# A change to a kernel

A Trainium2 kernel in raw Bass. Each change is traced through the code before it is run; then its result is given, and at the end why.

## The inputs

From the reference program:

~~~python
kernel_name = 'mk_adaln_d1_jaxref_r4_bd6188'
_drawn_inputs = setup_inputs
def setup_inputs(seed: int=0):
    np.random.seed(seed)
    _w = jnp.asarray
    def _L0_attn_setup():
        import jax, jax.numpy as jnp
        import numpy as np
        D_MODEL = 256
        N_HEADS = 16
        SEQ_LEN = 512
        BATCH = 4
        D_HEAD = D_MODEL // N_HEADS
        key = jax.random.key(seed)
        ks = jax.random.split(key, 5)
        s = 1.0 / np.sqrt(D_MODEL)
        x = jax.random.normal(ks[0], (BATCH, SEQ_LEN, D_MODEL), dtype=jnp.float32)
        W_qkv = jax.random.uniform(ks[1], (3 * D_MODEL, D_MODEL), jnp.float32, -s, s)
        b_qkv = jax.random.uniform(ks[2], (3 * D_MODEL,), jnp.float32, -s, s)
        W_o = jax.random.uniform(ks[3], (D_MODEL, D_MODEL), jnp.float32, -s, s)
        b_o = jax.random.uniform(ks[4], (D_MODEL,), jnp.float32, -s, s)
        return {'x': x, 'W_qkv': W_qkv, 'b_qkv': b_qkv, 'W_o': W_o, 'b_o': b_o}
    _L0_attn_in = _L0_attn_setup()
    def _L0_ffn_setup():
        import jax, jax.numpy as jnp
        import numpy as np
        D_MODEL, D_FF, N_EXPERTS, TOP_K = (256, 512, 8, 2)
        B, S = (2, 512)
        key = jax.random.key(seed)
        k1, k2, k3, k4 = jax.random.split(key, 4)
        scale = 0.02
        return {'x': jax.random.normal(k1, (B, S, D_MODEL), dtype=jnp.float32), 'gate_w': jax.random.normal(k2, (D_MODEL, N_EXPERTS), dtype=jnp.float32) * scale, 'w1': jax.random.normal(k3, (N_EXPERTS, D_MODEL, D_FF), dtype=jnp.float32) * scale, 'w2': jax.random.normal(k4, (N_EXPERTS, D_FF, D_MODEL), dtype=jnp.float32) * scale}
    _L0_ffn_in = _L0_ffn_setup()
    _L0_c = _w((lambda *s: np.random.randn(*s).astype(np.float32) * 0.05)(4, 256))
    _L0_wmod = _w((lambda *s: np.random.randn(*s).astype(np.float32) * 0.05)(256, 6 * 256) * 256 ** (-0.5))
    _d = {'L0_attn_x': _L0_attn_in['x'], 'L0_attn_W_qkv': _L0_attn_in['W_qkv'], 'L0_attn_b_qkv': _L0_attn_in['b_qkv'], 'L0_attn_W_o': _L0_attn_in['W_o'], 'L0_attn_b_o': _L0_attn_in['b_o'], 'L0_ffn_gate_w': _L0_ffn_in['gate_w'], 'L0_ffn_w1': _L0_ffn_in['w1'], 'L0_ffn_w2': _L0_ffn_in['w2'], 'L0_c': _L0_c, 'L0_wmod': _L0_wmod}
    _x0 = _d['L0_attn_x']
    _d['L0_attn_x'] = jax.random.normal(jax.random.fold_in(jax.random.key(seed), 1), (4, 1024, 256), dtype=_x0.dtype)
    del _x0
    return _d
def setup_inputs(seed=0):
    import zlib
    import numpy as np
    out = dict(_drawn_inputs(seed))
    spreads = {}
    factors = {'L0_attn_W_qkv': 7.467,
     'L0_attn_b_qkv': 8.0,
     'L0_attn_W_o': 5.903,
     'L0_attn_b_o': 21.513,
     'L0_ffn_gate_w': 4.912,
     'L0_ffn_w1': 4.274,
     'L0_ffn_w2': 4.233,
     'L0_c': 3.062,
     'L0_wmod': 3.011}
    for name, (base, spread) in spreads.items():
        noise = np.random.default_rng([zlib.crc32(name.encode()), seed]).standard_normal(out[name].shape)
        drawn = base * np.exp(spread * noise) if base else spread * noise
        out[name] = jnp.asarray(drawn.astype(out[name].dtype))
    for name, factor in factors.items():
        out[name] = (out[name] * factor).astype(out[name].dtype)
    return out
~~~

## The kernel

This version passes the check below. Parts that the changes do not touch are left out, as marked.

~~~python
import struct
from contextlib import ExitStack
import concourse.bass as bass
from concourse import mybir
F32 = mybir.dt.float32
FR = mybir.dt.float32r
BF16 = mybir.dt.bfloat16
I32 = mybir.dt.int32
U32 = mybir.dt.uint32
ACT = mybir.ActivationFunctionType
ALU = mybir.AluOpType
AX = mybir.AxisListType
B, T, D, H = 4, 1024, 256, 16
NT = T // 128
E, FF = 8, 512
NG = 4 * B
NEG = -1.0e30
EPS = 1e-5
NW = 24
LAG = 3
TWO_MINUS_ONES = struct.unpack("<f", struct.pack("<I", 0xBF80BF80))[0]
WARM = 16
SLOTS = 5
SEGS = ((0, 3), (3, 4))
NF = (B * T * 2 + E * 127) // 128
NA = -(-((B - 1) * T * 2 - E * 127) // 128)
NL = (B - 1) * T * 2 // 128 + E
PAIRS = (6, 16)
RANGE = ((0, NL), (NA, NF))
EMPTY = 128 * (NF - NA)
def maxima_of(tiles):
    blocks = []
    for h in range(4):
        for q in tiles:
            blocks += [(h, q, 0, 4, False), (h, q, 4, q + 1, True)] if q >= 4 else [(h, q, 0, q + 1, True)]
    return blocks
MAXES_0 = maxima_of(range(4)) + maxima_of(range(4, 8))
MAXES_G = maxima_of(range(8))
NM0 = len(maxima_of(range(4)))
NM = len(MAXES_G)
LEAD = 34
CROW = 1.5
AHEAD = (17, 5)
MOD2_AT = -20
NEXT_QK = (-32, -36, -29, -22)
QK_AT = (9, 11, 18.5, 20.5)
SD1_AT, REP2_AT = -9, -5
SCORES = [(f, j, p) for f in range(2) for j in range(4 * f + 4) for p in range(2)]
def maxima(g):
    return MAXES_G if g else MAXES_0
def ahead(g, f):
    return 0 if g else AHEAD[f]
ROWS = [(which, n, part) for which, parts in enumerate(((0, 0, 0, 1, 1, 2), (0, 1, 2, 0, 1, 0)))
        for part in range(3) for n in range(6) if parts[n] == part]
def slot_of(g):
    return (g - (NG - 3)) % 3
def is_cut(n):
    f, j, _ = SCORES[n]
    return j >= 4 * f
def schedule():
    order, at, now = [], {}, [0]
    def run(parts):
        for n, (delay, step) in enumerate(parts):
            if delay and n:
                at.setdefault(now[0] + delay, []).insert(0, [(0, step)] + parts[n + 1:])
                return
            order.append(step)
    def place(w, k, parts):
        at.setdefault(NW * w + k, []).append(parts)
    def stats(b):
        return ([(min(n, 1), ("stat", b, n)) for n in range(NT)]
                + [(0.5, ("rstd", 1, b, n, 2)) for n in range(16)])
    def opening():
        def split(half):
            return [(kind, 0, which, half) for which in range(2) for kind in ("qk", "qk_hi", "qk_lo")]
        stat = [("stat", 0, n) for n in range(NT)]
        first, second = split(0), split(1)
        steps = stat[:4] + [("root", 0, 0), ("norm", 0, 0, 0), ("norm", 0, 0, 1), stat[4], ("mod",), ("clear",), ("tr", 0, 0, 0), ("trd",)]
        steps += stat[5:] + [first[0], ("root", 0, 1), *first[1:3], ("norm", 0, 1, 0), *first[3:], ("norm", 0, 1, 1)]
        steps += [("v", 0, 0), ("v", 0, 1), ("sd", 0, 0), ("rep", 0, 0)]
        steps += [("stat", 1, n) for n in range(NT)] + [("tr", 0, 0, 1), ("tr", 0, 1, 1)] + second
        steps += [("v", 0, 2), ("v", 0, 3), ("sd", 0, 1), ("rep", 0, 1)]
        return steps + [("root", 1, 2)]
    def ln2(b, wait=3, pace=1, rest=0.5, n4=4):
        parts, d = [(0, ("x2", b))], 0
        for n in range(NT):
            parts.append((d, ("stat2", b, n)))
            d = 1 if n % pace == pace - 1 else 0
        parts += [(d if n == 0 else rest if n % (n4 if pace > 1 else 1) == 0 else 0, ("rstd", 2, b, n, 2)) for n in range(16)]
        return parts + [(1 if tp else wait, ("h2", b, tp)) for tp in range(4)] + [(1, ("h2st", b))]
    def recip(u, wait=11):
        return [(0, ("lsum", u)), (wait, ("recip", u)), (1, ("lrec", u)), (1, ("lrep", u))]
    def logits(b, tp, rest=0.5):
        return [(0, ("lgt", b, tp)), (1, ("lg", b, tp)), (rest, ("top", b, tp, 0)), (rest, ("top", b, tp, 1))]
    def route(s, rest, many=1):
        return [(0 if n % many else rest, ("route", s, n)) for n in range(NR)]
    def table(s, at, rest, late):
        steps, places = seg_tiles(s) * 2 // PAIRS[s], []
        for c in range(steps):
            places.append((at + 4 * rest * c, [(rest if n else 0, ("hot", s, c, n)) for n in range(2)]))
            places.append((at + 4 * rest * c + 3 * rest + late, [(0, ("tok", s, c))]))
        places.append((at + 4 * rest * steps + late, [(rest, ("table", s, n)) for n in range(5)]))
        return places
    def combine(n):
        return [(0, ("comb", n)), (0.5, ("out_st", n))]
    def one(*step):
        return [(0, step)]
    nw = NW
# ... lines 109 to 121 left out
        for tp in range(4):
            place((2, 3, 6, 10)[b], 4 + tp if b == 1 else 18 + 1.5 * tp, one("bias", b, tp))
    for u in range(2 * B):
        for n in range(4 if u else 0):
            which, half = n // 2, n % 2
            if u == 1:
                place(0, NEXT_QK[n] - 1, one("qka", u, which, half))
            place(*((0, NEXT_QK[n]) if u == 1 else (2 * u - 3, QK_AT[n])), [(0, ("qk", u, which, half)), (1, ("qk_hi", u, which, half)), (2, ("qk_lo", u, which, half))])
        if u:
            place(*((0, SD1_AT) if u == 1 else (2 * u - 3, 24)), one("sd", u, 2))
        if u < 2 * B - 1:
            place(2 * u + 2, 7, [(0, ("lsum", u)), (4, ("recip", u)), (1, ("lrec", u)), (2, ("lrep", u))])
            place(*((2 * u + 2, 17) if u < 6 else (NG - 1, 6.5)), one("div", u))
    place(1, 12, one("gates"))
    place(0, -3, one("bvb"))
    place(0, 1, one("bvo"))
    place(0, 2, one("boa"))
    for b in range(B - 1):
        for tp, k in enumerate((20, 22, 23, 25)):
            place(4 * b + 4, k, one("out", b, tp))
    for b in range(B - 2):
        place(4 * b + 7, 10, ln2(b))
        for tp in range(4):
            place(4 * b + 8, 9 + 2 * tp, logits(b, tp))
    place(NG - 3, 4, ln2(B - 2, 2, 2))
    for tp in range(4):
        place(NG - 3, 16 + 2 * tp, logits(B - 2, tp))
    place(NG - 2, 0, route(0, 1))
    place(NG - 1, 16, one("weights", 0))
    for k, parts in table(0, 12, 0.5, 2):
        place(NG - 2, k, parts)
    for w, k, e in ((NG - 4, 4, 0), (NG - 3, 4, 3), (NG - 3, 5, 4), (NG - 3, 6, 5), (NG - 3, 7, 6), (NG - 3, 8, 7), (NG - 3, 10, 1),
                    (NG - 2, 4, 2)):
        place(w, k, one("wload", 0, e))
    for n, e in enumerate((0, 3, 4, 5, 6, 7, 1)):
        place(NG - 3, 14 + 3 * n, one("split", e))
# ... lines 158 to 160 left out
        place(NG - 1, 2 + e, one("wload", 1, e))
        if e < 3:
            place(NG - 1, 6 + e, one("wload", 1, 4 + e))
        place(NG - 1, 20 + e, [(0, ("cut", e)), (0.5, ("rest", e))])
    for t in range(3):
        place(NG - 1, 18 + 2 * t, one("xload", t))
    for g in range(NG):
        if g > 1:
            place(*((0, REP2_AT) if g == 2 else (g - 2, 2)), one("rep", g, 2))
        for f, n in ((2, NM),) if g else ((0, NM0), (1, NM)):
            place(g, n // 2 - LEAD - (f == 0), [(0.5 if g and i else 0, ("cmax", g, f, i)) for i in range(f == 0, 6)]
                  + [(CROW if g else 1 if f == 0 else 2, ("crow", g, f))])
        if g == 0:
# ... lines 174 to 210 left out
    at = {}
    def place(k, parts):
        at.setdefault(k, []).append(parts)
    place(0, recip(2 * B - 1, 1))
    place(4, one("div", 2 * B - 1))
    for tp in range(4):
        place(5 + tp, one("out", B - 1, tp))
    place(9, ln2(B - 1, 1, 4, 1, 6))
    for tp in range(4):
        place(15 + tp, logits(B - 1, tp, 0))
    place(20, route(1, 1, 2))
    for k, parts in table(1, 26, 1, 1):
# ... lines 223 to 225 left out
        place(NL + 2.5 + 0.6 * n, one("gat", n))
        place(NL + 4.5 + 0.6 * n, combine(n))
    for n in range(3 * NT, B * NT):
        place(NF + 2, one("gat", n))
        place(NF + 8 + n - 3 * NT, combine(n))
    now[0] = 0
    early = {0: [("rest", 5), ("cut", 6)], 1: [("rest", 6), ("cut", 7), ("rest", 7)]}
    order += [("wload", 1, 7), ("od", NG - 1), ("turnx", 0), ("xload", 3), ("cut", 4), ("turnx", 1), ("xload", 4), ("rest", 4), ("cut", 5)]
    for t in range(NF + 12 + NT):
        now[0] = t
        if 0 <= t - 3 < NF:
            order.append(("ystore", t - 3))
        if t < NF:
            order.append(("up", t))
        if t + 2 < NF:
            order.append(("turnx", t + 2))
        if t + 5 < NF:
            order.append(("xload", t + 5))
        if 0 <= t - 1 < NF:
            order.append(("turnh", t - 1))
        order += early.get(t, [])
        if 0 <= t - 2 < NF:
            order.append(("down", t - 2))
        while at and min(at) <= (t if t < NF + 11 + NT else max(at)):
            now[0] = min(at)
            while at[now[0]]:
                run(at[now[0]].pop(0))
            del at[now[0]]
    return order
def seg_tiles(s):
    return (SEGS[s][1] - SEGS[s][0]) * NT
ROUTE = ((5, 1, 3, 3, 2, 4, 2, 4, 4, 4, 5), (5, 1, 4, 4, 4, 5, 2, 4, 4, 5, 6))
NR = len(ROUTE[0])
RING = 10
def gat_ring(n):
    return n % RING if n < 3 * NT else RING + n - 3 * NT
SIGNALS = {
# ... lines 263 to 325 left out
FIRST = {"c0": 16, "gbb": 16 * B, "wm0": 16, "wm1": 16, "ld_xa": 16, "ld_x0": 16, "ld_x1": 16, "ld_x2": 16, "ld_x3": 16, "ld_w": 16, "ld_bq": 16, "ld_o": 48, "ld_gw": 16,
         "ld_io": 32, "const": 13, "tok0": 1, "cu0": 7, "neg": 3, "neg_p": 4, "cs": 1, "po0": 1}
PX_READER = {"mod": ("mod", 1), "mod2": ("mod2", 1), "gates": ("gt", 1), "tr": ("hT", 1), "trd": ("mod", 1), "v": ("v", 1), "qk": ("sf", 1),
             "crow": ("ct", 1), "bvo": ("bvo", 1), "out": ("oa", 1), "lgt": ("h2t", 1), "lg": ("lg", 1), "route": ("route", 1), "tok": ("tok", 1)}
EARLY = {("tr", 0, 0, 0): 0, ("trd",): 1, ("qk", 0, 0, 0): 3, ("qk", 0, 1, 0): 4, ("tr", 0, 0, 1): 2, ("tr", 0, 1, 1): 5,
         ("qk", 0, 0, 1): 0, ("qk", 0, 1, 1): 1, ("v", 0, 0): 3, ("v", 0, 1): 4, ("v", 0, 2): 5, ("v", 0, 3): 2}
XN_LAST = {"tr": "px", "gates": "gd", "out": "om", "lg": "px"}
class Signal:
    def __init__(self, sem):
        self.sem, self.n, self.before, self.after = sem, 0, {}, {}
class Lane:
    def __init__(self, eng):
        self.eng, self.seen = eng, {}
    def wait_ge(self, sig, value):
        if value > self.seen.get(sig, 0):
            self.eng.wait_ge(sig.sem, value)
            self.seen[sig] = value
def adaln_block(nc, x, wqkvT, b_qk, b_v, woT, b_o, gate_w, w1, w2, cT, wmod, iota, out):
    ctx = ExitStack()
    def sb(name, shape, dt=F32, c=None):
        return (c or ctx).enter_context(nc.sbuf_tensor(name, shape, dt))
    def ps(name, shape, c=None):
        return (c or ctx).enter_context(nc.psum_tensor(name, shape, F32))
    with ctx:
        ident = sb("ident", [128, 128])
        identb = sb("identb", [128, 128], BF16)
        MT = sb("MT", [128, 128], BF16)
        XB = sb("XB", [128, NT, D])
        G3 = sb("G3", [128, B, 3, D])
        SBB, CBB, GA = [G3[:, :, i, :] for i in range(3)]
        MOD = sb("MOD", [128, 12, B])
        MS = sb("MS", [128, 4, B])
        LG = sb("LG", [128, B * NT, E])
        V8 = sb("V8", [128, B * NT, 8])
        I8 = sb("I8", [128, B * NT, 8], U32)
        IF = sb("IF", [128, B * NT, 2])
        TW = sb("TW", [128, 2, B * NT])
        OH = sb("OH", [128, 2, B * NT, E], BF16)
        OM = sb("OM", [128, B * NT, E], BF16)
        CC = sb("CC", [128, 25, E])
        TI = sb("TI", [128, E], I32)
        TF = sb("TF", [128, 4, E])
        CU = [sb(f"CU{i}", [128, 4 + E]) for i in range(6)]
        RM = sb("RM", [128, E])
        DI = sb("DI", [128, B * NT * 2], I32)
        DF = sb("DF", [128, 2, B * NT * 2])
        TK = sb("TK", [128, 2, NF])
        TM1 = sb("TM1", [128, 2, NF])
        DU = sb("DU", [128, NF - NA])
        TMI = sb("TMI", [128, NF], I32)
        TOK = sb("TOK", [128, NF], U32)
        ROW = sb("ROW", [128, NF], U32)
        TQ = sb("TQ", [1, 2, NF])
        TE = sb("TE", [1, NF], I32)
        IO = sb("IO", [128, 128])
        PI = sb("PI", [128, 1])
        EP = sb("EP", [128, 1])
        LOW = sb("LOW", [128, 128], BF16)
        ONE = sb("ONE", [128, 128], BF16)
        XN = sb("XN", [128, 4, D])
        H2 = XN[:, 0:2, :].rearrange("p a (k n) -> p (a k) n", k=2)
        BNS = sb("BNS", [128, 2, 6])
        MV = sb("MV", [128, B * NT, 2])
        RS = sb("RS", [128, B * NT])
        RT = sb("RT", [128, B * NT])
        VE = sb("VE", [128, B * NT])
        GW = sb("GW", [128, 2, E])
        att = ExitStack()
        XA = sb("XA", [128, (B - 1) * NT, D], F32, att)
        hT = sb("hT", [128, 2, T], F32, att)
        W = sb("W", [128, 2, 768], F32, att)
        SF = sb("SF", [128, 2, 512], F32, att)
        V = [sb("V0", [128, NT, H, 17], F32, att)]
        SP = sb("SP", [128, 3, 2, T], BF16, att)
        ZR = sb("ZR", [3, T], BF16, att)
        QK = sb("QK", [128, 3, 4, 2, T], BF16, att)
        PR = sb("PR", [128, SLOTS, 2, 512], F32, att)
        V.append(sb("V1", [128, NT, H, 17], F32, att))
        OS = sb("OS", [128, 2, T], F32, att)
        JK = sb("JK", [128, 2, 512], BF16, att)
        MK = sb("MK", [128, 512], BF16, att)
        MXA = sb("MXA", [128, 2, 4, 8], F32, att)
        MXF = sb("MXF", [128, 2, 4, 4], F32, att)
        CR = sb("CR", [128, 4, 8], F32, att)
        CP = sb("CP", [128, 3, 4, 8], BF16, att)
        CPH = sb("CPH", [128, 2, 3, 4, 4], BF16, att)
        CT = sb("CT", [96, 2, 128], BF16, att)
        BO = sb("BO", [128, D], F32, att)
        OP = sb("OP", [128, 2, T], F32, att)
        LP = sb("LP", [128, T], F32, att)
        LC = LP[:, 0:64]
        BVB = LP[:, 0:256].rearrange("p (c n) -> p c n", c=2)
        WO = sb("WO", [128, 2, D], F32, att)
        BQ = sb("BQ", [128, 4], F32, att)
        BV = sb("BV", [128, 2], F32, att)
        CS = sb("CS", [128, 2, B], F32, att)
        TM = sb("TM", [128, 2, D], F32, att)
        GBO = TM[:, 0, :]
# ... lines 424 to 428 left out
        HOTS = [[sb("OLO0", [128, 2, PAIRS[0], 128], BF16, hot), sb("OHI0", [128, 2, PAIRS[0], NL], BF16, hot),
                 sb("OHX0", [128, 2, PAIRS[0], 2, NL], BF16, hot)]]
        hot.close()
        ffn = ExitStack()
        W1S = sb("W1S", [128, E, 2, 2, FF], FR, ffn)
        W1H, W1L = W1S[:, :, 0, :, :], W1S[:, :, 1, :, :]
        W2S = sb("W2S", [128, E, 2, 4, D], FR, ffn)
        W2H, W2L = W2S[:, :, 0, :, :], W2S[:, :, 1, :, :]
        XT = sb("XT", [128, 2, 2, 2, 128], FR, ffn)
        HS = sb("HS", [128, 2, FF], F32, ffn)
        HT = sb("HT", [128, 2, 2, 4, 128], FR, ffn)
        YO = sb("YO", [128, 4, D], F32, ffn)
        sb("PAD1", [128, D], F32, ffn)
        XL = sb("XL", [128, 3, D], F32, ffn)
        GB = sb("GB", [128, B, D], F32, ffn)
        end = ExitStack()
        YG = [sb(f"YG{i}", [128, 2, D], F32, end) for i in range(4)]
        XR = [sb(f"XR{i}", [128, D], F32, end) for i in range(4)]
        G3R = G3[:, :, :, :].rearrange("p b t n -> p (b t) n")
# ... lines 448 to 458 left out
        PX = ps("PX", [128, 512])
        pat = ExitStack()
        PS = [ps(f"PS{i}", [128, 512], pat) for i in range(3)]
        PM = [ps(f"PM{i}", [128, 512], pat) for i in range(3)]
        PO = ps("PO", [128, 512], pat)
        pat.close()
        pff = ExitStack()
        PHT = [ps(f"PHT{i}", [128, 4, 128], pff) for i in range(2)]
        PY = [ps("PY0", [128, 512], pff)]
        PXT = ps("PXT", [128, 4, 128], pff)
        PH = [ps(f"PH{i}", [128, 512], pff) for i in range(2)]
        PY.append(ps("PY1", [128, 512], pff))
        pff.close()
        CD = nc.dram_tensor("CD", [NG, 96, 128], BF16).ap()
        CDH = nc.dram_tensor("CDH", [2, 48, 128], BF16).ap()
        SD = nc.dram_tensor("SD", [2 * B, 3, 2, 128, T], BF16).ap()
        LD = nc.dram_tensor("LD", [2 * B, 8, T], F32).ap()
        GD = nc.dram_tensor("GD", [32, 128], F32).ap()
        X2 = nc.dram_tensor("X2", [B, T, D], F32).ap()
        H2D = nc.dram_tensor("H2D", [B * T, D], F32).ap()
        YT = nc.dram_tensor("YT", [EMPTY + B * T * 2, D], F32).ap()
        LR = nc.dram_tensor("LR", [2 * B, 8, T], F32).ap()
        order = schedule()
        names = dict.fromkeys(n for by in (FIRST, *SIGNALS.values()) for n in by)
        S = {n: Signal(ctx.enter_context(nc.semaphore(f"s_{n}"))) for n in names}
# ... lines 484 to 506 left out
        def after(name, *step):
            return S[name], S[name].after[step]
        def read_done(lane, step):
            if step[:2] == ("qk", 0):
                lane.wait_ge(*after("sub_d", "qk_hi", *step[1:]))
            else:
                name, add = PX_READER[step[0]]
                lane.wait_ge(S[name], S[name].before[step] + add)
        def px_free(lane, step):
            if px_before[step] is not None:
                read_done(lane, px_before[step])
        def turned(lane, b, half):
            if (b, half) == (0, 0):
                lane.wait_ge(*after("hT", "tr", 0, 0, 0))
                lane.wait_ge(*after("mod", "trd"))
            else:
                lane.wait_ge(*after("hT", "tr", b, 1, half))
        def xn_free(lane, step):
            if xn_before[step] is not None:
                name = XN_LAST[xn_before[step][0]]
                lane.wait_ge(*after(name, *xn_before[step]))
        def bank(step):
            return (*PM, *PS, PX)[EARLY.get(step, 6)]
        def bank_free(lane, i):
            read_done(lane, px_seen[i])
        def raw(e):
            if 4 <= e < 6:
                return G3R[:, 4 * (e - 4):4 * (e - 3), :]
            return XN[:, :, :] if e == 6 else W2L[:, e].bitcast(F32)
        def sub_done(lane, key, stage):
            lane.wait_ge(*after("sub_d" if key[0] == 0 else "sub_p", stage, *key))
        def sd_done(lane, u, part, half=2):
            lane.wait_ge(*after(f"sd{part}", "sd", u, half if u else min(half, 1)))
            if u == 0 and part == 0:
                lane.wait_ge(*after("wm0", "sd", 0, 0))
        def xt(n0, n1):
            return XA[:, n0:n1, :] if n0 < (B - 1) * NT else XB[:, n0 - (B - 1) * NT:n1 - (B - 1) * NT, :]
        def x2_tiles(b):
            return X2[b].rearrange("(t p) d -> p t d", p=128)
        def store_wait(lane, tiles):
            for t in range(tiles - 4, tiles):
                lane.wait_ge(*after(f"ys{t % 4}", "ystore", t))
        def yo_done(lane, t):
            lane.wait_ge(*after("yo_d" if t < NL else "yo_a", "down", t))
        def od_wait(lane, g):
            lane.wait_ge(*after(f"od{g % 2}", "od", g))
        def sync_program(eng):
            sp = Lane(eng)
# ... lines 555 to 560 left out
            def copy_row(g, half, which, n, part):
                u, r, r0 = g // 2, slot_of(g), 64 * (g % 2)
                sl = slice(512 * (half == 1), T - 512 * (half == 0))
                eng.dma_start(QK[16 * n:16 * n + 16, r, :, which, sl],
                              SD[u, part, which, r0:r0 + 64, sl].rearrange("(h r) t -> r h t", r=16)
                              ).then_inc(S["rep_a" if half == 0 else f"rep{r}"].sem, 16)
            def store(u, half, part, which):
                for n in ((half,) if half < 2 else (0, 1)):
                    if part == 2:
                        sub_done(sp, (u, which, n), "qk_lo")
                    else:
                        sp.wait_ge(*after(("hi", "mid")[part], ("qk_hi", "qk_lo")[part], u, which, n))
                sl = slice(512 * (half == 1), T - 512 * (half == 0))
                name = "wm0" if (u, half, part, which) == (0, 0, 0, 0) else f"sd{part}"
                eng.dma_start(SD[u, part, which, :, sl], SP[:, part, which, sl]).then_inc(S[name].sem, 16)
# ... lines 576 to 726 left out
        def gpsimd_program(eng):
# ... lines 728 to 731 left out
            def turn(name):
                if newest:
                    po.wait_ge(S[newest[0]], done[newest[0]])
                done[name] += 1
                newest[:] = [name]
# ... lines 737 to 766 left out
            for step in order:
                kind, *a = step
                if kind == "qk_hi" and a[0] > 0:
                    u, which, half = a
                    q = SF[:, ring_sf[u, which, half] % 2, :]
                    po.wait_ge(*after("hi", *step))
                    turn("sub_p")
                    eng.tensor_tensor(q, q, SP[:, 0, which, half * 512:(half + 1) * 512], ALU.subtract).then_inc(S["sub_p"].sem, 1)
                elif kind == "qk_lo" and a[0] > 0:
                    u, which, half = a
                    sl = slice(half * 512, (half + 1) * 512)
                    po.wait_ge(*after("mid", *step))
                    turn("sub_p")
                    eng.tensor_tensor(SP[:, 2, which, sl], SF[:, ring_sf[u, which, half] % 2, :], SP[:, 1, which, sl],
# ... lines 781 to 786 left out
                elif kind == "div" and a[0] != 6:
                    u = a[0]
                    po.wait_ge(*after("lrep", "lrep", u))
                    if 2 * u + 3 < NG:
                        po.wait_ge(*after("cp", "cmax", 2 * u + 3, 2, 5))
                    turn("div_p")
                    eng.tensor_tensor(OP[:, u % 2, :], OP[:, u % 2, :], LP[:, :], ALU.mult).then_inc(S["div_p"].sem, 1)
                elif kind == "out":
                    b, tp = a
                    buf = (XN[:, 2:4, :], TM[:, :, :])[tp % 2]
                    po.wait_ge(*after("oa", *step))
                    turn("om")
                    eng.tensor_tensor(buf, buf, GA[:, b:b + 1, :].broadcast_to([128, 2, D]), ALU.mult).then_inc(S["om"].sem, 1)
                    xs = xt(b * NT + 2 * tp, b * NT + 2 * tp + 2)
                    po.wait_ge(S["om"], S["om"].before[step] + 1)
                    po.wait_ge(*after("bias", "bias", b, 3))
                    turn("om")
                    eng.tensor_tensor(xs, xs, buf, ALU.add).then_inc(S["om"].sem, 1)
                elif kind == "bias":
                    b, tp = a
                    xs = xt(b * NT + 2 * tp, b * NT + 2 * tp + 2)
                    if tp == 0:
                        po.wait_ge(*after("gb", "gates"))
                        po.wait_ge(*after("bvo", "boa"))
                        turn("gbo")
                        eng.tensor_tensor(GBO, GA[:, b, :], BO[:, :], ALU.mult).then_inc(S["gbo"].sem, 1)
                    po.wait_ge(*after("norm", "norm", b, 1, 1))
                    turn("bias")
                    eng.tensor_tensor(xs, xs, GBO.unsqueeze(1).broadcast_to([128, 2, D]), ALU.add).then_inc(S["bias"].sem, 1)
                elif kind == "h2" and a[0] < B - 1:
                    b, tp = a
                    xs = xt(b * NT + 2 * tp, b * NT + 2 * tp + 2)
                    po.wait_ge(*after("h2a", *step))
                    turn("h2")
                    eng.tensor_tensor(xs, xs, CBB[:, b:b + 1, :].broadcast_to([128, 2, D]), ALU.mult).then_inc(S["h2"].sem, 1)
                    po.wait_ge(S["h2"], S["h2"].before[step] + 1)
                    turn("h2")
                    eng.tensor_tensor(xs, xs, SBB[:, b:b + 1, :].broadcast_to([128, 2, D]), ALU.add).then_inc(S["h2"].sem, 1)
                elif kind == "hot" and a[2] == 1:
# ... lines 826 to 828 left out
                    _, high, both = [t[:, (c % 2) * (1 - s)] for t in HOTS[s]]
                    po.wait_ge(*after("hot", *step))
                    if c > 1:
                        po.wait_ge(*after("px", "tok", s, c - 2))
                    turn("both")
                    eng.tensor_tensor(both[:, :, 1, :], high, IO[:, j0 + 1:j0 + 1 + np].unsqueeze(2).broadcast_to([128, np, t1 - t0]),
                                      ALU.mult).then_inc(S["both"].sem, 1)
                elif kind == "xload":
                    t = a[0]
                    po.wait_ge(*after("table", "table", int(t >= NA), 4))
                    for b in range(B if t >= NA else B - 1):
                        po.wait_ge(S[f"h2s{b}"], 16)
                    if t >= 3:
                        po.wait_ge(*after("fx", "turnx", t - 3))
                    else:
                        po.wait_ge(*after("mx", "max", NG - 1, NM - 1))
                    eng.indirect_dma_start(
                        XL[:, t % 3, :], None, H2D[0:(B if t >= NA else B - 1) * T, :], bass.IndirectOffsetOnAxis(ap=TOK[:, t:t + 1], axis=0),
# ... lines 847 to 853 left out
        def scalar_program(eng):
# ... lines 855 to 861 left out
            for step in order:
                kind, *a = step
                if kind == "gates":
                    ac.wait_ge(*after("px", *step))
                    xn_free(ac, step)
                    eng.activation(XN[0:32, 0, 0:128], PX[0:32, 0:128], ACT.Copy).then_inc(S["gt"].sem, 1)
                elif kind == "root":
                    b, h = a
# ... lines 870 to 873 left out
                elif kind == "norm" and a != [0, 0, 1]:
                    b, half, i = a
                    if b > 1:
                        ac.wait_ge(*after("rstd", "rstd", 1, b, 15, 2))
                    else:
                        ac.wait_ge(*after("rstd", "root", b, 2 if b else half))
                    xn_free(ac, step)
                    for n in range(b * NT + 4 * half + 2 * i, b * NT + 4 * half + 2 * i + 2):
# ... lines 882 to 905 left out
                elif kind == "qk_hi" and a[0] == 0:
                    u, which, half = a
                    ac.wait_ge(*after("px", "qk", *a))
                    ac.wait_ge(S["ld_bq"], 16)
                    eng.activation(SP[:, 0, which, half * 512:(half + 1) * 512], bank(("qk", *a))[:, :], ACT.Identity,
                                   bias=BQ[:, 2 * which:2 * which + 1]).then_inc(S["hi"].sem, 1)
                elif kind == "qk_hi":
                    u, which, half = a
                    ac.wait_ge(*after("sf", "qk", u, which, half))
                    sd_done(ac, u - 1, 0)
                    eng.activation(SP[:, 0, which, half * 512:(half + 1) * 512], SF[:, ring_sf[u, which, half] % 2, :],
                                   ACT.Copy).then_inc(S["hi"].sem, 1)
                elif kind == "score":
                    g, n, i = a
# ... lines 920 to 923 left out
                    if m // 2 >= SLOTS:
                        ac.wait_ge(S["pv"], (m // 2 - SLOTS) // 2 + 1)
                    eng.activation(PR[:, slot, i, c0:512], PS[m % 3][:, c0:512], ACT.Exp, scale=0.25).then_inc(S["exp"].sem, 1)
                elif kind == "pv":
                    g, f, j = a
                    if j == 4 * f + 3:
                        ac.wait_ge(*after("pv", *step))
                        if g >= 2:
                            od_wait(ac, g - 2)
                        eng.activation(OS[:, g % 2, 512 * f:512 * f + 512], PO[:, :], ACT.Copy).then_inc(S["os"].sem, 1)
                elif kind == "out":
                    b, tp = a
# ... lines 936 to 941 left out
                    else:
                        xn_free(ac, step)
                        if b == B - 1:
                            ac.wait_ge(*after("sp_d", "rest", 6))
                    if tp >= 2:
                        ac.wait_ge(*after("om", "out", b, tp - 2))
                    eng.activation(buf, PX[:, :].rearrange("p (t d) -> p t d", t=2), ACT.Copy).then_inc(S["oa"].sem, 1)
                elif kind == "h2":
                    b, tp = a
                    ac.wait_ge(*after("rstd", "rstd", 2, b, 15, 2))
                    ac.wait_ge(S[f"x2{b}"], 16)
                    for n in range(b * NT + 2 * tp, b * NT + 2 * tp + 2):
                        eng.activation(xt(n, n + 1)[:, 0, :], xt(n, n + 1)[:, 0, :], ACT.Identity, bias=RT[:, n:n + 1],
                                       scale=RS[:, n:n + 1]).then_inc(S["h2a"].sem, 1)
                elif kind == "lgt":
                    ac.wait_ge(*after("px", *step))
                    xn_free(ac, step)
                    eng.activation(H2[:, :, :].rearrange("p a n -> p (a n)"), PX[:, :], ACT.Copy).then_inc(S["h2t"].sem, 1)
                elif kind == "route" and a[1] == 0:
                    s = a[0]
                    sl = slice(SEGS[s][0] * NT, SEGS[s][1] * NT)
                    ac.wait_ge(*after("route", *step))
                    eng.activation(TW[:, 1, sl], TW[:, 0, sl], ACT.Exp).then_inc(S["tw"].sem, 1)
                elif kind == "split":
                    e = a[0]
                    ac.wait_ge(S[f"w0{e}"], 16)
                    eng.activation(W1H[:, e], W1L[:, e].bitcast(F32), ACT.Copy).then_inc(S["sp_a"].sem, 1)
                elif kind == "cut" and a[0] >= 5:
                    e = a[0]
                    ac.wait_ge(*after(f"w0{e}", "wload", 1, e))
                    ac.wait_ge(*after("st", "score", NG - 1, len(SCORES) - 1, 1))
                    if e > 5:
                        ac.wait_ge(*after("pv", "pv", NG - 1, 1, 7))
                    eng.activation(W2H[:, e], raw(e), ACT.Copy).then_inc(S["sp_a"].sem, 1)
                elif kind == "turnx":
                    t = a[0]
                    ac.wait_ge(*after("fx", *step))
                    if t >= 2:
                        ac.wait_ge(*after("fh", "up", t - 2))
                    else:
                        ac.wait_ge(*after("pv", "pv", NG - 1, 1, 7))
                    eng.activation(XT[:, t % 2, 0, :, :], PXT[:, 0:2, :], ACT.Copy).then_inc(S["xhi"].sem, 1)
                elif kind == "up":
                    t = a[0]
                    ac.wait_ge(*after("fh", *step))
                    if t >= 2:
                        ac.wait_ge(*after("ft", "turnh", t - 2))
                    eng.activation(HS[:, t % 2, :], PH[t % 2][:, :], ACT.Silu).then_inc(S["silu"].sem, 1)
                elif kind == "turnh":
                    t = a[0]
                    ac.wait_ge(*after("ft", *step))
                    if t >= 2:
                        ac.wait_ge(*after("fy", "down", t - 2))
                    else:
                        od_wait(ac, NG - 1)
                    eng.activation(HT[:, t % 2, 0, :, :], PHT[t % 2][:, :, :], ACT.Copy).then_inc(S["hhi"].sem, 1)
                elif kind == "down" and a[0] >= NL:
                    t = a[0]
                    ac.wait_ge(*after("fy", *step))
                    ac.wait_ge(*after(f"ys{t % 4}", "ystore", t - 4))
                    eng.activation(YO[:, t % 4, :], PY[t % 2][:, 0:256], ACT.Copy).then_inc(S["yo_a"].sem, 1)
                elif kind == "comb":
                    n = a[0]
                    r = gat_ring(n)
                    ac.wait_ge(*after(f"yg{r}", "gat", n))
                    ac.wait_ge(*after("wt", "weights", n // (3 * NT)))
                    eng.activation(YG[r][:, 0, :], YG[r][:, 0, :], ACT.Copy, scale=TW[:, 0, n:n + 1]).then_inc(S["cmb_a"].sem, 1)
        def vector_program(eng):
            dv = Lane(eng)
            def passed(dv, s, which, c):
                tiles, first = (slice(0, NF), CU[1][0:1, 4:4 + E]) if s == 0 else (slice(NA, NF), TF[0:1, 3, :])
                for n, e in enumerate(which):
                    dv.wait_ge(S["route"], c + n)
                    eng.scalar_tensor_tensor(out=TQ[:, 1, tiles], in0=IO[0:1, tiles], scalar=first[:, e:e + 1], in1=TQ[:, 1, tiles],
                                             op0=ALU.is_ge, op1=ALU.add).then_inc(S["route"].sem, 1)
            def route(dv, step, s, part):
                n0, nt = SEGS[s][0] * NT, seg_tiles(s)
                sl, js, rt, c = slice(n0, n0 + nt), slice(2 * n0, 2 * (n0 + nt)), S["route"], S["route"].before[step]
# ... lines 1020 to 1024 left out
                def wide(t):
                    return t.unsqueeze(1).broadcast_to([128, nt, E])
# ... lines 1027 to 1126 left out
            for step in order:
# ... lines 1128 to 1168 left out
                    eng.reciprocal(RS[:, sl], VE[:, sl]).then_inc(S["rstd"].sem, 1)
                    dv.wait_ge(S["rstd"], c + 1)
                    eng.scalar_tensor_tensor(out=RT[:, sl], in0=MV[:, sl, 0], scalar=-1.0, in1=RS[:, sl], op0=ALU.mult,
                                             op1=ALU.mult).then_inc(S["rstd"].sem, 1)
# ... lines 1173 to 1188 left out
                        eng.tensor_scalar(ve, MV[:, sl, 1], EPS, None, ALU.add).then_inc(S["rstd"].sem, 1)
# ... lines 1190 to 1193 left out
                                          ALU.logical_shift_right).then_inc(S["rstd"].sem, 1)
                    elif n == 2:
                        eng.tensor_scalar(rs.bitcast(I32), rs.bitcast(I32), -1.0, float(0x5F3759DF), ALU.mult,
                                          ALU.add).then_inc(S["rstd"].sem, 1)
                    elif n == 15:
                        eng.scalar_tensor_tensor(out=rt, in0=MV[:, sl, 0], scalar=-1.0, in1=rs, op0=ALU.mult,
                                                 op1=ALU.mult).then_inc(S["rstd"].sem, 1)
                    elif n % 4 == 3:
                        eng.tensor_tensor(rt, rs, rs, ALU.mult).then_inc(S["rstd"].sem, 1)
                    elif n % 4 == 0:
                        eng.tensor_tensor(rt, rt, ve, ALU.mult).then_inc(S["rstd"].sem, 1)
                    elif n % 4 == 1:
                        eng.tensor_scalar(rt, rt, -0.5, 1.5, ALU.mult, ALU.add).then_inc(S["rstd"].sem, 1)
                    else:
                        eng.tensor_tensor(rs, rs, rt, ALU.mult).then_inc(S["rstd"].sem, 1)
# ... lines 1209 to 1214 left out
                    eng.scalar_tensor_tensor(out=SF[:, n % 2, :], in0=bank(("qk", *a))[:, :], scalar=BQ[:, 2 * which:2 * which + 1],
                                             in1=SP[:, 0, which, half * 512:(half + 1) * 512], op0=ALU.add,
                                             op1=ALU.subtract).then_inc(S["sub_d"].sem, 1)
# ... lines 1218 to 1396 left out
                elif kind == "cut" and a[0] < 5:
                    e = a[0]
                    dv.wait_ge(*after(f"w0{e}", "wload", 1, e))
                    if e == 4:
                        dv.wait_ge(*after("st", "score", NG - 1, len(SCORES) - 1, 1))
                    eng.tensor_copy(W2H[:, e], raw(e)).then_inc(S["sp_d"].sem, 1)
                elif kind == "rest":
                    e = a[0]
                    dv.wait_ge(*after("sp_d" if e < 5 else "sp_a", "cut", e))
                    eng.tensor_tensor(W2L[:, e], raw(e), W2H[:, e].bitcast(F32), ALU.subtract).then_inc(S["sp_d"].sem, 1)
                elif kind == "turnx":
                    t = a[0]
                    dv.wait_ge(*after("xhi", *step))
                    eng.tensor_tensor(XT[:, t % 2, 1, :, :], PXT[:, 0:2, :], XT[:, t % 2, 0, :, :].bitcast(F32),
                                      ALU.subtract).then_inc(S["xlo"].sem, 1)
                elif kind == "turnh":
                    t = a[0]
                    dv.wait_ge(*after("hhi", *step))
                    eng.tensor_tensor(HT[:, t % 2, 1, :, :], PHT[t % 2][:, :, :], HT[:, t % 2, 0, :, :].bitcast(F32),
                                      ALU.subtract).then_inc(S["hlo"].sem, 1)
                elif kind == "down" and a[0] < NL:
                    t = a[0]
                    dv.wait_ge(*after("fy", *step))
                    if t >= 4:
                        dv.wait_ge(*after(f"ys{t % 4}", "ystore", t - 4))
                    eng.tensor_copy(YO[:, t % 4, :], PY[t % 2][:, 0:256]).then_inc(S["yo_d"].sem, 1)
                elif kind == "comb":
# ... lines 1424 to 1433 left out
        def tensor_program(eng):
            pe = Lane(eng)
            expert = {}
            def expert_of(t):
                pe.wait_ge(*after("table", "table", int(t >= NA), 4))
                return eng.value_load(TE[0:1, t:t + 1], min_val=0, max_val=E - 1)
            def products(out_, stat, high, low, v, n):
                for j, (part, wt) in enumerate(((0, high), (0, low), (1, high))):
                    for c in range(n):
                        last = eng.matmul(out_, stat[:, part, c, :], wt[:, bass.ds(v, 1), c, :].rearrange("p a n -> p (a n)"),
                                          start=(j == 0 and c == 0), stop=(j == 2 and c == n - 1))
                return last
            def mod_columns(WM, cols, first=0):
                for i, col in enumerate(cols, first):
                    for k in range(2):
                        last = eng.matmul(PX[:, i * B:(i + 1) * B], WM[:, k, col:col + 128], CS[:, k, :], start=(k == 0),
                                          stop=(k == 1))
                return last
# ... lines 1452 to 1454 left out
            for step in order:
# ... lines 1456 to 1468 left out
                elif kind == "gates":
                    pe.wait_ge(*after("mod2", "mod2", 7))
                    px_free(pe, step)
                    eng.transpose(PX[0:32, 0:128], MOD[:, 4:12, :].rearrange("p a b -> p (a b)"),
                                  ident[:, :]).then_inc(S["px"].sem, 1)
                elif kind == "tr":
                    b, k, half = a
# ... lines 1476 to 1560 left out
                elif kind == "pv":
# ... lines 1562 to 1572 left out
                    for i in range(4):
                        last = eng.matmul(PO[32 * i:32 * i + 17, c0:512], V[g // 4 % 2][:, j, 4 * (g % 4) + i, :],
                                          PR[:, (m - 1 + i // 2) % SLOTS, i % 2, c0:512], start=(j == 0), stop=(j == 4 * f + 3),
                                          skip_group_check=True)
                    last.then_inc(S["pv"].sem, 1)
                elif kind == "out":
                    b, tp = a
# ... lines 1580 to 1616 left out
                elif kind == "route" and a[1] == 1:
                    s = a[0]
                    n0, nt = SEGS[s][0] * NT, seg_tiles(s)
                    om, end = OM[:, n0:n0 + nt, :].rearrange("p a n -> p (a n)"), (nt + 1) * E
                    pe.wait_ge(*after("route", "route", s, 0))
                    pe.wait_ge(S["const"], 13)
                    px_free(pe, step)
# ... lines 1624 to 1626 left out
                        last = eng.matmul(PX[:, i * E:nt * E], ONE[:, :] if i else LOW[:, :], om[:, 0:(nt - i) * E],
                                          start=(i == 0), stop=(i == nt - 1), skip_group_check=True)
                    last.then_inc(S["px"].sem, 1)
                elif kind == "turnx":
                    t = a[0]
                    pe.wait_ge(*after(f"xl{t % 3}", "xload", t))
                    if t >= 1:
                        pe.wait_ge(*after("xlo", "turnx", t - 1))
                    else:
                        pe.wait_ge(*after("mx", "max", NG - 1, NM - 1))
                    eng.transpose(PXT[:, 0, :], XL[:, t % 3, 0:128], ident[:, :])
                    eng.transpose(PXT[:, 1, :], XL[:, t % 3, 128:256], ident[:, :]).then_inc(S["fx"].sem, 1)
                elif kind == "up":
                    t = a[0]
                    if t == 0:
                        expert[0] = expert_of(0)
                    pe.wait_ge(*after("xlo", "turnx", t))
                    pe.wait_ge(S["sp_d"], S["sp_d"].before["cut", 0])
                    if t >= 2:
                        pe.wait_ge(*after("silu", "up", t - 2))
                    last = products(PH[t % 2][:, :], XT[:, t % 2, :, :, :], W1H, W1L, expert[t], 2)
                    if t + 1 < NF:
# ... lines 1649 to 1660 left out
                elif kind == "down":
                    t = a[0]
                    pe.wait_ge(*after("hlo", "turnh", t))
                    pe.wait_ge(*after("sp_d", "rest", E - 1))
                    if t >= 2:
                        yo_done(pe, t - 2)
                    else:
                        pe.wait_ge(*after("os", "pv", NG - 1, 1, 7))
                    products(PY[t % 2][:, 0:256], HT[:, t % 2, :, :, :], W2H, W2L, expert[t], 4).then_inc(S["fy"].sem, 1)
        block = ctx.enter_context(nc.Block())
        @block.sync
        def _(eng):
            sync_program(eng)
        @block.gpsimd
        def _(eng):
            gpsimd_program(eng)
        @block.scalar
        def _(eng):
            scalar_program(eng)
        @block.vector
        def _(eng):
            vector_program(eng)
        @block.tensor
        def _(eng):
            tensor_program(eng)
def kernel(**inputs):
# ... lines 1687 to 1706 left out
    for name, a in src.items():
        a = np.ascontiguousarray(a)
        arrays[f"in_{name}"] = a
        args.append(nc.dram_tensor(f"in_{name}", a.shape, mb.dt.from_np(a.dtype), kind="ExternalInput").ap())
    args.append(nc.dram_tensor("out_0", (4, 1024, 256), mb.dt.float32, kind="ExternalOutput").ap())
# ... lines 1712 to 1715 left out
~~~

## The check

Each version is built for the chip and then run in the instruction-level simulator with its race detector on. The run must end, and the outputs must be finite and agree with the reference within bounds. A version can fail by a data race, a semaphore race, a deadlock, NaN or inf, wrong values, a read of memory that it has not written, or a refusal by the build. The simulator fills memory that was never written with NaN and refuses most reads of bytes that still belong to an earlier tile.

## Change 1, to the kernel above

~~~diff
--- before.py
+++ after.py
@@ -43,7 +43,6 @@
 AHEAD = (17, 5)
 MOD2_AT = -20
 NEXT_QK = (-32, -36, -29, -22)
-QK_AT = (9, 11, 18.5, 20.5)
 SD1_AT, REP2_AT = -9, -5
 SCORES = [(f, j, p) for f in range(2) for j in range(4 * f + 4) for p in range(2)]
 def maxima(g):
@@ -81,12 +80,12 @@
         steps += [("stat", 1, n) for n in range(NT)] + [("tr", 0, 0, 1), ("tr", 0, 1, 1)] + second
         steps += [("v", 0, 2), ("v", 0, 3), ("sd", 0, 1), ("rep", 0, 1)]
         return steps + [("root", 1, 2)]
-    def ln2(b, wait=3, pace=1, rest=0.5, n4=4):
+    def ln2(b, wait=3, pace=1, rest=0.5, n4=1):
         parts, d = [(0, ("x2", b))], 0
         for n in range(NT):
             parts.append((d, ("stat2", b, n)))
             d = 1 if n % pace == pace - 1 else 0
-        parts += [(d if n == 0 else rest if n % (n4 if pace > 1 else 1) == 0 else 0, ("rstd", 2, b, n, 2)) for n in range(16)]
+        parts += [(d if n == 0 else rest if n % n4 == 0 else 0, ("rstd", 2, b, n, 2)) for n in range(16)]
         return parts + [(1 if tp else wait, ("h2", b, tp)) for tp in range(4)] + [(1, ("h2st", b))]
     def recip(u, wait=11):
         return [(0, ("lsum", u)), (wait, ("recip", u)), (1, ("lrec", u)), (1, ("lrep", u))]
@@ -126,9 +125,9 @@
             which, half = n // 2, n % 2
             if u == 1:
                 place(0, NEXT_QK[n] - 1, one("qka", u, which, half))
-            place(*((0, NEXT_QK[n]) if u == 1 else (2 * u - 3, QK_AT[n])), [(0, ("qk", u, which, half)), (1, ("qk_hi", u, which, half)), (2, ("qk_lo", u, which, half))])
+            place(*((0, NEXT_QK[n]) if u == 1 else (2 * u - 3, (9, 11)[u % 2] + 2 * n)), [(0, ("qk", u, which, half)), (1, ("qk_hi", u, which, half)), (2, ("qk_lo", u, which, half))])
         if u:
-            place(*((0, SD1_AT) if u == 1 else (2 * u - 3, 24)), one("sd", u, 2))
+            place(*((0, SD1_AT) if u == 1 else (2 * u - 3, 23)), one("sd", u, 2))
         if u < 2 * B - 1:
             place(2 * u + 2, 7, [(0, ("lsum", u)), (4, ("recip", u)), (1, ("lrec", u)), (2, ("lrep", u))])
             place(*((2 * u + 2, 17) if u < 6 else (NG - 1, 6.5)), one("div", u))
@@ -143,12 +142,12 @@
         place(4 * b + 7, 10, ln2(b))
         for tp in range(4):
             place(4 * b + 8, 9 + 2 * tp, logits(b, tp))
-    place(NG - 3, 4, ln2(B - 2, 2, 2))
+    place(NG - 3, 4, ln2(B - 2, 1, 1, 0.5, 4))
     for tp in range(4):
-        place(NG - 3, 16 + 2 * tp, logits(B - 2, tp))
-    place(NG - 2, 0, route(0, 1))
+        place(NG - 3, 19 + 2 * tp, logits(B - 2, tp))
+    place(NG - 2, 3, route(0, 1))
     place(NG - 1, 16, one("weights", 0))
-    for k, parts in table(0, 12, 0.5, 2):
+    for k, parts in table(0, 14, 0.5, 2):
         place(NG - 2, k, parts)
     for w, k, e in ((NG - 4, 4, 0), (NG - 3, 4, 3), (NG - 3, 5, 4), (NG - 3, 6, 5), (NG - 3, 7, 6), (NG - 3, 8, 7), (NG - 3, 10, 1),
                     (NG - 2, 4, 2)):
@@ -164,6 +163,8 @@
         place(NG - 1, 20 + e, [(0, ("cut", e)), (0.5, ("rest", e))])
     for t in range(3):
         place(NG - 1, 18 + 2 * t, one("xload", t))
+    for t in range(2):
+        place(NG - 1, 23.5, one("turnx", t))
     for g in range(NG):
         if g > 1:
             place(*((0, REP2_AT) if g == 2 else (g - 2, 2)), one("rep", g, 2))
@@ -229,23 +230,23 @@
         place(NF + 2, one("gat", n))
         place(NF + 8 + n - 3 * NT, combine(n))
     now[0] = 0
-    early = {0: [("rest", 5), ("cut", 6)], 1: [("rest", 6), ("cut", 7), ("rest", 7)]}
-    order += [("wload", 1, 7), ("od", NG - 1), ("turnx", 0), ("xload", 3), ("cut", 4), ("turnx", 1), ("xload", 4), ("rest", 4), ("cut", 5)]
+    early = {t: [("cut", 5 + t), ("rest", 5 + t)] for t in range(3)}
+    order += [("wload", 1, 7), ("od", NG - 1), ("xload", 3), ("xload", 4), ("cut", 4), ("rest", 4)]
     for t in range(NF + 12 + NT):
         now[0] = t
-        if 0 <= t - 3 < NF:
-            order.append(("ystore", t - 3))
+        if 0 <= t - 4 < NF:
+            order.append(("ystore", t - 4))
         if t < NF:
             order.append(("up", t))
         if t + 2 < NF:
             order.append(("turnx", t + 2))
         if t + 5 < NF:
             order.append(("xload", t + 5))
+        if 0 <= t - 3 < NF:
+            order.append(("down", t - 3))
         if 0 <= t - 1 < NF:
             order.append(("turnh", t - 1))
         order += early.get(t, [])
-        if 0 <= t - 2 < NF:
-            order.append(("down", t - 2))
         while at and min(at) <= (t if t < NF + 11 + NT else max(at)):
             now[0] = min(at)
             while at[now[0]]:
@@ -434,11 +435,12 @@
         W1H, W1L = W1S[:, :, 0, :, :], W1S[:, :, 1, :, :]
         W2S = sb("W2S", [128, E, 2, 4, D], FR, ffn)
         W2H, W2L = W2S[:, :, 0, :, :], W2S[:, :, 1, :, :]
+        sb("PAD2", [128, 128], F32, ffn)
         XT = sb("XT", [128, 2, 2, 2, 128], FR, ffn)
         HS = sb("HS", [128, 2, FF], F32, ffn)
         HT = sb("HT", [128, 2, 2, 4, 128], FR, ffn)
         YO = sb("YO", [128, 4, D], F32, ffn)
-        sb("PAD1", [128, D], F32, ffn)
+        sb("PAD1", [128, 128], F32, ffn)
         XL = sb("XL", [128, 3, D], F32, ffn)
         GB = sb("GB", [128, B, D], F32, ffn)
         end = ExitStack()
@@ -816,6 +818,8 @@
                 elif kind == "h2" and a[0] < B - 1:
                     b, tp = a
                     xs = xt(b * NT + 2 * tp, b * NT + 2 * tp + 2)
+                    if b == B - 2:
+                        po.wait_ge(*after("cp", "cmax", NG - 2, 2, 5))
                     po.wait_ge(*after("h2a", *step))
                     turn("h2")
                     eng.tensor_tensor(xs, xs, CBB[:, b:b + 1, :].broadcast_to([128, 2, D]), ALU.mult).then_inc(S["h2"].sem, 1)
@@ -979,8 +983,9 @@
                     if t >= 2:
                         ac.wait_ge(*after("fh", "up", t - 2))
                     else:
-                        ac.wait_ge(*after("pv", "pv", NG - 1, 1, 7))
-                    eng.activation(XT[:, t % 2, 0, :, :], PXT[:, 0:2, :], ACT.Copy).then_inc(S["xhi"].sem, 1)
+                        ac.wait_ge(*after("pv", "pv", NG - 1, 1, 5))
+                    i = 2 * (t % 2)
+                    eng.activation(XT[:, t % 2, 0, :, :], PXT[:, i:i + 2, :], ACT.Copy).then_inc(S["xhi"].sem, 1)
                 elif kind == "up":
                     t = a[0]
                     ac.wait_ge(*after("fh", *step))
@@ -1407,7 +1412,8 @@
                 elif kind == "turnx":
                     t = a[0]
                     dv.wait_ge(*after("xhi", *step))
-                    eng.tensor_tensor(XT[:, t % 2, 1, :, :], PXT[:, 0:2, :], XT[:, t % 2, 0, :, :].bitcast(F32),
+                    i = 2 * (t % 2)
+                    eng.tensor_tensor(XT[:, t % 2, 1, :, :], PXT[:, i:i + 2, :], XT[:, t % 2, 0, :, :].bitcast(F32),
                                       ALU.subtract).then_inc(S["xlo"].sem, 1)
                 elif kind == "turnh":
                     t = a[0]
@@ -1630,16 +1636,17 @@
                 elif kind == "turnx":
                     t = a[0]
                     pe.wait_ge(*after(f"xl{t % 3}", "xload", t))
-                    if t >= 1:
-                        pe.wait_ge(*after("xlo", "turnx", t - 1))
+                    if t >= 2:
+                        pe.wait_ge(*after("xlo", "turnx", t - 2))
                     else:
                         pe.wait_ge(*after("mx", "max", NG - 1, NM - 1))
-                    eng.transpose(PXT[:, 0, :], XL[:, t % 3, 0:128], ident[:, :])
-                    eng.transpose(PXT[:, 1, :], XL[:, t % 3, 128:256], ident[:, :]).then_inc(S["fx"].sem, 1)
+                    i = 2 * (t % 2)
+                    eng.transpose(PXT[:, i, :], XL[:, t % 3, 0:128], ident[:, :])
+                    eng.transpose(PXT[:, i + 1, :], XL[:, t % 3, 128:256], ident[:, :]).then_inc(S["fx"].sem, 1)
+                    if t == 0:
+                        expert[0] = expert_of(0)
                 elif kind == "up":
                     t = a[0]
-                    if t == 0:
-                        expert[0] = expert_of(0)
                     pe.wait_ge(*after("xlo", "turnx", t))
                     pe.wait_ge(S["sp_d"], S["sp_d"].before["cut", 0])
                     if t >= 2:
~~~

### Trace

1. The diff in order.
   - `QK_AT` goes. `qk` moves to `(9, 11)[u % 2] + 2 * n` and `sd` to 23. Touches PX, SF, SP.
   - `ln2` for batch 2 gets pace 1 and n4=4. `logits` move to 19, `route(0)` to NG-2 at 3, `table(0)` to 14.
   - `turnx` 0 and 1 move into wave NG-1 at 23.5.
   - In the tail, `ystore` lags 4, `down` lags 3 and precedes `turnh`, and `early` is regrouped.
   - `PAD2` (512 bytes) is added before XT; `PAD1` shrinks from 1024 to 512.
   - Pool `h2` for b=2 gains a wait on `cp`.
   - PXT is split into halves `i = 2 * (t % 2)`. The ACT wait drops from pv 7 to pv 5. The PE wait goes from `xlo` t-1 to t-2.
   - `expert_of(0)` moves to `turnx` 0.

2. QK timing. For odd u above 1 the four `qk` steps sit at 11, 13, 15, 17, and the last `qk_lo` is at 17+1+2=20, before `sd` at 23. For even u above 0 the last is at 18. PX reuse is protected by `px_free`, which follows `px_before`; the lines that compute `px_before` are left out.

3. Can the new Pool wait deadlock? Batch 2 `ln2` starts at 4 in wave 13. Its eight `stat2` run from 4 to 11, `rstd` from 12 to 13.5, and `h2` from 14.5. `cmax` for g=14 is placed at 48//2-34=-10, which is wave 13 at 14, with its sixth part at 16.5. So the wait precedes its producer in the list, which is harmless if another engine produces `cp`. The Pool `div` branch waits on `cp` in the same manner, but the line that increments it is left out. No printed DVE step between 14.5 and 16.5 needs `h2`; `logits` start at 19. No cycle appears.

4. Where does XT land? Att offsets per partition: XA 24576, hT to 32768, W 38912, SF 43008, V0 51712, SP 64000, ZR 66048, QK 115200, PR 135680. PR slots are 4096 bytes, so slot 4 is 131584 to 135680. If ffn starts where att starts (those lines are left out), W1S and W2S end at 131072, PAD2 at 131584, and XT takes 131584 to 135680: exactly slot 4.

5. Does pv 5 then suffice? With 24 scores a wave, wave 15 starts at index 360. For f=1, j=5 is n=18 and 19, indices 378 and 379, slots 3 and 4. j=6 uses 380 and 381 (slots 0, 1), and j=7 uses 382 and 383 (slots 2, 3). The last reader of slot 4 is `("pv", NG - 1, 1, 5)`, the new wait. The relaxed wait is exact, for both halves of XT.

6. The other moved ffn tiles. HS is 135680 to 139776, in V1 (ends 144384). HT is 139776 to 147968, in V1 and OS. YO is 147968 to 152064, in OS (ends 152576). XL stays at 152576. HS is written after `fh`, which follows all pv on PE, where matmuls complete in order. HT waits for `od_wait(ac, NG - 1)`. YO follows `fy`, which follows `hlo` and so `hhi`. Total space is unchanged.

7. Tail order. At iteration 3: `up` 3, `turnx` 5, `down` 0, `turnh` 2. ACT's `turnh` 2 waits `fy` of `down` 0, already issued on PE. `cut` 7 and `rest` 7 are at iteration 2, before `down` 0. A middle trip, t=40: `turnh` 39 waits `down` 37, issued just before it. At the end, NF=71: `down` 70 is at 73 and `ystore` 70 at 74. `gat` 24 at 73 is on sync, and earlier `out_st` on sync need only gathers that precede it. No cycle.

8. `expert_of(0)` waits for `after("table", "table", 0, 4)`. The table ends near 14+16+2+2=34 in wave 14, about 10 in wave 15, before 23.5. TE is written by then.

9. Is PXT free at 23.5? Allocation after PX: PS0-2 take banks 1-3, PM0-2 banks 4-6, PO bank 7. The second set puts PHT on 1-2, PY0 on 3, PXT on 4 (PM0). The PE waits for `max(NG-1, NM-1)`, whose steps were placed before 0 of that wave. PM0 is free, and the wait can be met. ACT's pv 5 wait does not block PE, since neither early `turnx` on PE waits for ACT.

10. Are the two PXT halves safe together? PXT is `[128, 4, 128]` fp32, 2048 bytes: one bank. Half 0 is columns 0-255 and half 1 columns 256-511, over all 128 partitions, hence all four quadrants. Bytes are disjoint; the bank is not.

11. First trips. PE `turnx` 0 writes half 0 and raises `fx`. PE `turnx` 1 waits only for `xl1` and the same `mx`, then writes half 1. ACT meanwhile may run `eng.activation(XT[:, t % 2, 0, :, :], PXT[:, i:i + 2, :], ACT.Copy)` on half 0 once `fx` 0 and pv 5 are in. DVE reads half 0 after `xhi`. Nothing orders those reads against PE's write of half 1. The removed line `pe.wait_ge(*after("xlo", "turnx", t - 1))` did.

12. Does a later wait cover it? At iteration t, `up` t waits `xlo` t, and `turnx` t+2 also waits `xlo` t. The reads of tile t+1 end with `xlo` t+1. PE's steps between `turnx` t+1 and t+2 are `down` t-4 (`hlo` t-4), `turnh` t-2 (its wait lines are left out, its input is `silu` t-2) and `up` t. ACT does `turnx` t+1 after `silu` t-1, so `silu` t-2 does not cover it. For t=10, the transpose of tile 12 into half 0 has no printed order with ACT or DVE reading tile 11 in half 1.

13. There is a read pair too: DVE reads tile 0 after `xhi` 0 while ACT goes on to read tile 1 from the same bank; ACT waits for `fx` 1 and pv 5, not `xlo` 0. The Trainium skill's PSUM page says any two of TensorE, ScalarE and VectorE on one bank and quadrant collide, disjoint columns and reads against reads included, and that guarding must be by bank and quadrant, not by address. The transposes' flags do no harm, since nothing accumulates in PXT.

14. Weighing. Space, XT overlay, tail order and the Pool wait hold on the printed lines. The one fault that stays open is steps 11 to 13: PE, ACT and DVE on PXT's bank without order, first at `turnx` 0 and 1. A checker that compares bytes alone would let it through. The forecast is a PSUM bank conflict.

Verdict before the run: it fails with a data race (chance of passing: 42 in 100).

### Result

The version failed with a data race.

~~~text
PsumBankConflict: PSUM bank conflict (core 0): Activation READ(PXT) and the earlier PE WRITE(PXT) both use PSUM bank 4, partitions 0-31, and nothing orders them: the earlier instruction is PE instruction #3326 and engine Activation is only synchronized with PE instructions through #3324.
Prior Instruction I-13990 :  PE Matmult out=[dt.float32@PXT_set+384:[[512, 128], [1, 128]]] in=[dt.float32@ident_set:[[128, 128], [1, 128]], dt.float32@XL_set+384:[[768, 128], [1, 128]]] start_tensor_calc=True stop_tensor_calc=True is_transpose=True tile_size=(128, 128) tile_position=(0, 0)  update:S[s_fx]++1
Current Instruction I-4178 : ACT Activation wait:S[s_fx]>=1 out=[dt.float32r@XT_set:[[1024, 128], [1, 256]]] in=[dt.float32@PXT_set:[[512, 128], [1, 256]], 0, 1, 0] func=ActivationFunctionType.Copy  update:S[s_xhi]++1
~~~

## Trying a fix

Steps 10 to 13 found it. PE #3326 (offset 384) is the second transpose of `turnx` 1; ACT's read is `turnx` 0, ordered only through #3324. Both use bank 4. Since both `PXT` halves share that bank, PE's wait must return to `xlo` t-1, which also orders step 13's reads.

~~~diff
--- before.py
+++ after.py
@@ -1637,6 +1637,6 @@
                     t = a[0]
                     pe.wait_ge(*after(f"xl{t % 3}", "xload", t))
-                    if t >= 2:
-                        pe.wait_ge(*after("xlo", "turnx", t - 2))
+                    if t >= 1:
+                        pe.wait_ge(*after("xlo", "turnx", t - 1))
                     else:
                         pe.wait_ge(*after("mx", "max", NG - 1, NM - 1))
~~~

Each `turnx` write now follows the previous tile's DVE read, itself after ACT's, and ACT's next read needs the new `fx`. The new risk is a deadlock at `turnx` 1: PE waits for `xlo` 0, which needs ACT past pv 5. By `LAG` 3 that pv likely precedes 23.5 in PE's list, so no cycle shows. All eight banks are taken, so a second bank is no option. The reordered tail, which the stopped run never reached, is the remaining risk. Chance of passing: 83 in 100.

The patched version passed the check.

The pass bears out the cause and shows no deadlock; it was not run on a chip. The patch cures the fault and gives up the overlap of a tile's transposes with the previous tile's reads, so the split into halves no longer buys any. "must return" and "no option" go too far: `PH[1]` has its own bank, first written by `up` 1, so tile 1 could have used it. The forecast's place for pv 5 rests on left-out lines.

## Why change 1 failed

The rule that decides is the PSUM one, from the Trainium skill's PSUM page: two engines must not be unordered on one bank and quadrant, even at disjoint columns. Before the change, `pe.wait_ge(*after("xlo", "turnx", t - 1))` held each transpose back until both reads of the previous tile were over.

On a chip, overlapping accesses raise `PSUM_COLLISION` and the reader mostly gets wrong data, so it would be harmed (not run).

The trace in hindsight. Steps 10 and 11 decided it, and the 42 in 100 left more doubt than they allowed. The recount agrees: XT at 131584 to 135680, NM 48, NF 71, and the run confirms step 9's bank for `PXT`. Step 9's claim that the `max` steps precede the wave rests on left-out lines, as do parts of steps 2 to 5, 7 and 12, so step 14's "hold on the printed lines" goes too far. Step 12's list of PE's steps between two `turnx` omits the tail's own, such as `out` from `place(5 + tp, one("out", B - 1, tp))`; on the printed lines its example t=10 has none of these. The result settles step 14's doubt: for two engines in PSUM the checker goes by bank and quadrant, not by bytes alone. Step 13's ACT and DVE read pair is gone from the patched version, where `fx` 1 follows `xlo` 0. The reordered tail, the XT overlay with its wait on pv 5 and the new Pool wait also stood in the patched version, which passed.

To carry over. When a change double-buffers a PSUM tile, count the bytes of both halves: if they share a 2 KiB bank and a 32-partition quadrant, the accesses of any two engines to them must still be ordered, whatever the columns, two reads included.
